# A change to a kernel

A Trainium2 kernel in raw Bass. Each change is traced through the code before it is run; then its result is given, and at the end why.

## The inputs

The reference program's inputs, by name, type and shape:

~~~text
x: float32 [32, 64, 1024]
cond_128: float32 [32, 128]
L0_cond_W0: float32 [128, 128]
L0_cond_b0: float32 [128]
L0_cond_W1: float32 [128, 128]
L0_cond_b1: float32 [128]
L0_cond_W2: float32 [128, 8]
L0_cond_b2: float32 [8]
L0_cond_weight: float32 [8, 64, 64, 1]
L0_cond_bias_k: float32 [8, 64]
L0_ffn_W_base: float32 [1024, 1024]
L0_ffn_gate_W: float32 [8, 1024]
L0_ffn_A: float32 [8, 8, 1024]
L0_ffn_B: float32 [8, 1024, 8]
~~~

## The kernel

This version passes the check below.

~~~python
import concourse.bass as bass
from concourse import mybir
from contextlib import ExitStack
F32 = mybir.dt.float32
F32R = mybir.dt.float32r
U32 = mybir.dt.uint32
I32 = mybir.dt.int32
ACT = mybir.ActivationFunctionType
ALU = mybir.AluOpType
AX = mybir.AxisListType
P = 128
BATCH, CH, D = 32, 64, 1024
TOK = BATCH * CH
TILES = TOK // P
PAIRS = TILES // 2
KC = D // P
K = 8
E, R = 8, 8
ER = E * R
SCALING = 2.0
HID = 128
GZ = E + ER
OG = P // K
NG = CH // OG
G = 3
WIDTH = [364, 366, 366]
FIRST = [0, 364, 730]
NCOL = GZ + D
assert sum(WIDTH) == NCOL
SKIP = [GZ, 0, 0]
OUT0 = [0, WIDTH[0] - GZ, WIDTH[0] - GZ + WIDTH[1]]
OUTN = [WIDTH[0] - GZ, WIDTH[1], WIDTH[2]]
C_EMB, C_W0, C_W1, C_W2 = 0, 32, 160, 288
C_B0, C_B1, C_B2 = 296, 297, 298
C_MLP = 306
C_BK = 306
C_WL = C_BK + P
C_ALL = C_WL + NG * P
PC = 2
PIECES = G * KC // PC
PER_G = KC // PC
def build(nc, x, xt, wext, bt, small, out):
    x_t = x.rearrange("b c h -> (b c) h").rearrange("(t p) h -> t p h", p=P)
    out_t = out.rearrange("b c h -> (b c) h").rearrange("(t p) h -> t p h", p=P)
    with ExitStack() as ctx:
        def sb(name, shape, dt=F32):
            return ctx.enter_context(nc.sbuf_tensor(name, shape, dt))
        def ps(name):
            return ctx.enter_context(nc.psum_tensor(name, [P, 512], F32))
        def sem(name):
            return ctx.enter_context(nc.semaphore(name))
        w_raw = sb("w_raw", [P, KC * NCOL])
        w_hi = sb("w_hi", [P, KC * NCOL], F32R)
        w_lo = sb("w_lo", [P, KC * NCOL], F32R)
        fold = sb("fold", [P, PC * max(WIDTH)])
        w_part = sb("w_part", [P, NCOL])
        w_sum = sb("w_sum", [P, NCOL])
        b_hi = sb("b_hi", [P, D], F32R)
        b_lo = sb("b_lo", [P, D], F32R)
        xt_raw = sb("xt_raw", [P, 2, D])
        xt_hi = sb("xt_hi", [P, 2, D], F32R)
        xt_lo = sb("xt_lo", [P, 2, D], F32R)
        x_nat = sb("x_nat", [P, 2, D])
        z_hi = sb("z_hi", [P, NCOL], F32R)
        z_lo = sb("z_lo", [P, NCOL], F32R)
        out_sb = sb("out_sb", [P, 2, D])
        agg = sb("agg", [P, TILES, CH])
        blk_hi = sb("blk_hi", [P, 2, P], F32R)
        blk_lo = sb("blk_lo", [P, 2, P], F32R)
        bias = sb("bias", [P, TILES])
        par = sb("par", [P, C_ALL])
        act_g = sb("act_g", [P, 2, BATCH])
        ones = sb("ones", [P, P])
        att_max = sb("att_max", [BATCH, 1])
        att_exp = sb("att_exp", [BATCH, K])
        att_sum = sb("att_sum", [BATCH, 1])
        att_inv = sb("att_inv", [BATCH, 1])
        att_rep = sb("att_rep", [BATCH, OG, K])
        att_t = sb("att_t", [P, BATCH])
        att_diag = sb("att_diag", [P, OG, BATCH])
        ident32 = sb("ident32", [BATCH, BATCH])
        group_mask = sb("group_mask", [P, OG])
        ident = sb("ident", [P, P])
        ident_r = sb("ident_r", [P, P], F32R)
        expert_i = sb("expert_i", [P, E], I32)
        expert_no = sb("expert_no", [P, E])
        logits = sb("logits", [P, E])
        z_a = sb("z_a", [P, ER])
        top = sb("top", [P, 8])
        top_at = sb("top_at", [P, 8], U32)
        onehot = sb("onehot", [P, 2, E])
        ratio = sb("ratio", [P, 1])
        denom = sb("denom", [P, 1])
        weight = sb("weight", [P, 2])
        gate_a = sb("gate_a", [P, E])
        gate = sb("gate", [P, E])
        lora = sb("lora", [P, ER])
        lora_split = sb("lora_split", [P, 2, ER], F32R)
        lora_t = sb("lora_t", [P, P], F32R)
        z_ps = [ps(f"z_ps{g}") for g in range(G)]
        o_ps = [ps(f"o_ps{g}") for g in range(G)]
        t_ps = ps("t_ps")
        s_ps = ps("s_ps")
        mlp_loaded = sem("mlp_loaded")
        par_loaded = sem("par_loaded")
        bt_loaded = sem("bt_loaded")
        xt_loaded = [sem("xt_loaded_even"), sem("xt_loaded_odd")]
        xn_loaded = [sem("xn_loaded_even"), sem("xn_loaded_odd")]
        w_loaded = [sem(f"w_loaded{n}") for n in range(PIECES)]
        out_stored = [sem("out_stored_even"), sem("out_stored_odd")]
        consts = sem("consts")
        zeros_ready = sem("zeros_ready")
        expert_ready = sem("expert_ready")
        ident_ready = sem("ident_ready")
        mlp_mm = sem("mlp_mm")
        mlp_g = sem("mlp_g")
        att_step = sem("att_step")
        att_exped = sem("att_exped")
        att_mm = sem("att_mm")
        diag_ready = sem("diag_ready")
        bias_mm = sem("bias_mm")
        bias_ready = sem("bias_ready")
        agg_mm = sem("agg_mm")
        agg_ready = sem("agg_ready")
        w_hi_ready = sem("w_hi_ready")
        w_lo_ready = sem("w_lo_ready")
        fold_step = sem("fold_step")
        fold_g2 = sem("fold_g2")
        sum_mm = sem("sum_mm")
        sum_ready = sem("sum_ready")
        b_hi_ready = sem("b_hi_ready")
        b_lo_ready = sem("b_lo_ready")
        x_hi_ready = sem("x_hi_ready")
        x_lo_ready = sem("x_lo_ready")
        x_biased = sem("x_biased")
        z_done = sem("z_done")
        z_hi_ready = sem("z_hi_ready")
        z_lo_ready = sem("z_lo_ready")
        blk_hi_ready = sem("blk_hi_ready")
        blk_lo_ready = sem("blk_lo_ready")
        o_done = sem("o_done")
        gate_step = sem("gate_step")
        ratio_ready = sem("ratio_ready")
        lora_t_mm = sem("lora_t_mm")
        lora_t_ready = sem("lora_t_ready")
        main_done = sem("main_done")
        evacuated = sem("evacuated")
        GATE_STEPS = 13
        def w_cols(w, g, k):
            at = KC * FIRST[g] + k * WIDTH[g]
            return w[:, at:at + WIDTH[g]]
        def piece(w, n):
            g, q = n // PER_G, n % PER_G
            at = KC * FIRST[g] + q * PC * WIDTH[g]
            return w[:, at:at + PC * WIDTH[g]]
        def z_cols(z, g):
            return z[:, FIRST[g]:FIRST[g] + WIDTH[g]]
        block = ctx.enter_context(nc.Block())
        @block.sync
        def _(sp):
            def load_xt(t, parity):
                sp.dma_start(xt_raw[:, parity, :], xt[t]).then_inc(xt_loaded[parity], 16)
            def load_xn(t, parity):
                sp.dma_start(x_nat[:, parity, :], x_t[t]).then_inc(xn_loaded[parity], 16)
            sp.dma_start(par[:, 0:C_MLP], small[:, 0:C_MLP]).then_inc(mlp_loaded, 16)
            load_xt(0, 0)
            for n in range(PIECES):
                sp.dma_start(piece(w_raw, n), piece(wext, n)).then_inc(w_loaded[n], 16)
                if n == 1:
                    sp.dma_start(par[:, C_MLP:C_ALL], small[:, C_MLP:C_ALL]).then_inc(par_loaded, 16)
                if n == 7:
                    load_xt(1, 1)
            for half in range(2):
                sp.dma_start(out_sb[half * ER:(half + 1) * ER, 0, :], bt).then_inc(bt_loaded, 16)
            load_xn(0, 0)
            load_xn(1, 1)
            def step(j, parity, load=True):
                t = 2 * j + parity
                if load:
                    sp.wait_ge(x_lo_ready, t)
                    load_xt(t + 1, 1 - parity)
                sp.wait_ge(evacuated, G * t)
                sp.dma_start(out_t[t - 1], out_sb[:, 1 - parity, :]).then_inc(out_stored[1 - parity], 16)
                if load:
                    load_xn(t + 1, 1 - parity)
            step(0, 1)
            with sp.Fori(1, PAIRS - 1) as j:
                step(j, 0)
                step(j, 1)
            step(PAIRS - 1, 0)
            step(PAIRS - 1, 1, load=False)
            for g in range(G):
                sp.wait_ge(evacuated, G * (TILES - 1) + g + 1)
                cols = slice(OUT0[g], OUT0[g] + OUTN[g])
                sp.dma_start(out_t[TILES - 1][:, cols], out_sb[:, 1, cols]).then_inc(out_stored[1], 16)
            sp.wait_ge(out_stored[0], PAIRS * 16)
            sp.wait_ge(out_stored[1], (PAIRS - 1 + G) * 16)
        @block.gpsimd
        def _(pool):
            nc.gpsimd.memset(ones[:, :], 1.0).then_inc(consts, 1)
            nc.gpsimd.memset(ident32[:, :], 0.0).then_inc(consts, 1)
            nc.gpsimd.memset(group_mask[:, :], 1.0).then_inc(consts, 1)
            nc.gpsimd.memset(ident[:, :], 0.0).then_inc(consts, 1)
            nc.gpsimd.memset(blk_hi[:, :, :].bitcast(U32), 0).then_inc(zeros_ready, 1)
            nc.gpsimd.memset(blk_lo[:, :, :].bitcast(U32), 0).then_inc(zeros_ready, 1)
            pool.wait_ge(consts, 4)
            nc.gpsimd.affine_select(out=ident32[:, :], in_=ident32[:, :], compare_op=ALU.not_equal, fill=1.0,
                                    base=0, pattern=[[-1, BATCH]], channel_multiplier=1).then_inc(consts, 1)
            nc.gpsimd.affine_select(out=group_mask[:, :], in_=group_mask[:, :], compare_op=ALU.is_ge, fill=0.0,
                                    base=0, pattern=[[-K, OG]], channel_multiplier=1).then_inc(consts, 1)
            pool.wait_ge(consts, 6)
            nc.gpsimd.affine_select(out=group_mask[:, :], in_=group_mask[:, :], compare_op=ALU.is_ge, fill=0.0,
                                    base=K - 1, pattern=[[K, OG]], channel_multiplier=-1).then_inc(consts, 1)
            nc.gpsimd.affine_select(out=ident[:, :], in_=ident[:, :], compare_op=ALU.not_equal, fill=1.0,
                                    base=0, pattern=[[-1, P]], channel_multiplier=1).then_inc(consts, 1)
            nc.gpsimd.iota(expert_i[:, :], pattern=[[1, E]], base=0, channel_multiplier=0).then_inc(consts, 1)
            pool.wait_ge(consts, 9)
            nc.gpsimd.tensor_copy(expert_no[:, :], expert_i[:, :]).then_inc(expert_ready, 1)
            def x_low(t, parity):
                pool.wait_ge(x_hi_ready, t + 1)
                nc.gpsimd.tensor_tensor(xt_lo[:, parity, :], xt_raw[:, parity, :],
                                        xt_hi[:, parity, :].bitcast(F32), ALU.subtract).then_inc(x_lo_ready, 1)
            def fold_group(g):
                width = PC * WIDTH[g]
                n0 = PER_G * g
                pool.wait_ge(w_loaded[n0], 16)
                for q in range(1, PER_G):
                    pool.wait_ge(w_loaded[n0 + q], 16)
                    if q > 1:
                        pool.wait_ge(fold_step, n0 + q - 1)
                    nc.gpsimd.tensor_tensor(fold[:, 0:width], piece(w_raw, n0) if q == 1 else fold[:, 0:width],
                                            piece(w_raw, n0 + q), ALU.add).then_inc(fold_step, 1)
                pool.wait_ge(fold_step, n0 + PER_G - 1)
                nc.gpsimd.tensor_tensor(z_cols(w_part, g), fold[:, 0:WIDTH[g]], fold[:, WIDTH[g]:width],
                                        ALU.add).then_inc(fold_step, 1)
            def step(j, parity):
                t = 2 * j + parity
                x_low(t + 1, 1 - parity)
            x_low(0, 0)
            fold_group(0)
            x_low(1, 1)
            fold_group(1)
            step(0, 1)
            with pool.Fori(1, PAIRS - 1) as j:
                step(j, 0)
                step(j, 1)
            step(PAIRS - 1, 0)
        @block.scalar
        def _(act):
            def x_high(j, parity, first=False):
                t = 2 * j + parity
                act.wait_ge(xt_loaded[parity], (j + 1) * 16)
                if not first:
                    act.wait_ge(z_done, G * (t - 1))
                nc.scalar.activation(xt_hi[:, parity, :], xt_raw[:, parity, :], ACT.Copy).then_inc(x_hi_ready, 1)
            def w_high(n):
                act.wait_ge(w_loaded[n], 16)
                nc.scalar.activation(piece(w_hi, n), piece(w_raw, n), ACT.Copy).then_inc(w_hi_ready, 1)
            def z_high(t, g, first=False):
                act.wait_ge(z_done, G * t + g + 1)
                if not first:
                    act.wait_ge(o_done, G * (t - 1) + g + 1)
                nc.scalar.activation(z_cols(z_hi, g), z_ps[g][:, 0:WIDTH[g]], ACT.Copy).then_inc(z_hi_ready, 1)
            def block_high(t, parity, first=False):
                if not first:
                    act.wait_ge(o_done, G * (t - 1))
                for s in range(2):
                    rows = slice(CH * s, CH * (s + 1))
                    nc.scalar.activation(blk_hi[rows, parity, rows],
                                         agg[rows, bass.ds(t, 1), :].rearrange("p t c -> p (t c)"),
                                         ACT.Copy).then_inc(blk_hi_ready, 1)
            def sum_copy(g):
                act.wait_ge(sum_mm, g + 1)
                nc.scalar.activation(z_cols(w_sum, g), s_ps[:, 0:WIDTH[g]], ACT.Copy).then_inc(sum_ready, 1)
            def step(j, parity, last=False):
                t = 2 * j + parity
                z_high(t - 1, 2)
                act.wait_ge(lora_t_mm, t)
                nc.scalar.activation(lora_t[:, :], t_ps[:, 0:P], ACT.Copy).then_inc(lora_t_ready, 1)
                if not last:
                    x_high(j + parity, 1 - parity)
                z_high(t, 0)
                block_high(t, parity)
                z_high(t, 1)
                ratio_exp(t)
            def ratio_exp(t):
                act.wait_ge(gate_step, GATE_STEPS * t + 3)
                nc.scalar.activation(ratio[:, 0:1], top[:, 0:1], ACT.Exp, bias=top[:, 1:2],
                                     scale=-1.0).then_inc(ratio_ready, 1)
            nc.scalar.preload_act_table(ACT.Gelu)
            act.wait_ge(mlp_loaded, 16)
            for layer, at in ((0, C_B0), (1, C_B1)):
                act.wait_ge(mlp_mm, layer + 1)
                nc.scalar.activation(act_g[:, layer, :], s_ps[:, BATCH * layer:BATCH * (layer + 1)], ACT.Gelu,
                                     bias=par[:, at:at + 1]).then_inc(mlp_g, 1)
            nc.scalar.preload_act_table(ACT.Exp)
            act.wait_ge(att_step, 1)
            nc.scalar.activation(att_exp[:, :], s_ps[0:BATCH, 64:64 + K], ACT.Exp, bias=att_max[:, 0:1],
                                 accum_out=att_sum[:, 0:1]).then_inc(att_exped, 1)
            x_high(0, 0, first=True)
            for n in range(PER_G + 1):
                w_high(n)
            for g in range(NG):
                act.wait_ge(agg_mm, g + 1)
                src = (o_ps + [t_ps])[g][0:CH, :].rearrange("p (o t s) -> p t o s", o=OG, s=2)[:, :, :, 0]
                nc.scalar.activation(agg[0:CH, :, OG * g:OG * (g + 1)], src, ACT.Copy).then_inc(agg_ready, 1)
                w_high(PER_G + 1 + g)
            act.wait_ge(zeros_ready, 2)
            act.wait_ge(agg_ready, 2 * NG)
            block_high(0, 0, first=True)
            z_high(0, 0, first=True)
            sum_copy(0)
            x_high(0, 1, first=True)
            for n in range(2 * PER_G + 1, PIECES):
                w_high(n)
            z_high(0, 1, first=True)
            act.wait_ge(consts, 8)
            nc.scalar.activation(ident_r[:, :], ident[:, :], ACT.Copy).then_inc(ident_ready, 1)
            ratio_exp(0)
            act.wait_ge(bt_loaded, 32)
            nc.scalar.activation(b_hi[:, :], out_sb[:, 0, :], ACT.Copy).then_inc(b_hi_ready, 1)
            z_high(0, 2, first=True)
            act.wait_ge(lora_t_mm, 1)
            nc.scalar.activation(lora_t[:, :], t_ps[:, 0:P], ACT.Copy).then_inc(lora_t_ready, 1)
            sum_copy(1)
            sum_copy(2)
            x_high(1, 0)
            z_high(1, 0)
            block_high(1, 1, first=True)
            z_high(1, 1)
            ratio_exp(1)
            with act.Fori(1, PAIRS - 1) as j:
                step(j, 0)
                step(j, 1)
            step(PAIRS - 1, 0)
            step(PAIRS - 1, 1, last=True)
            z_high(TILES - 1, 2)
            act.wait_ge(lora_t_mm, TILES)
            nc.scalar.activation(lora_t[:, :], t_ps[:, 0:P], ACT.Copy).then_inc(lora_t_ready, 1)
        @block.vector
        def _(dve):
            def w_low(n):
                dve.wait_ge(w_hi_ready, n + 1)
                nc.vector.tensor_tensor(piece(w_lo, n), piece(w_raw, n), piece(w_hi, n).bitcast(F32),
                                        ALU.subtract).then_inc(w_lo_ready, 1)
            def z_low(t, g):
                dve.wait_ge(z_hi_ready, G * t + g + 1)
                nc.vector.tensor_tensor(z_cols(z_lo, g), z_ps[g][:, 0:WIDTH[g]], z_cols(z_hi, g).bitcast(F32),
                                        ALU.subtract).then_inc(z_lo_ready, 1)
            def block_low(t, parity):
                dve.wait_ge(blk_hi_ready, 2 * t + 2)
                for s in range(2):
                    rows = slice(CH * s, CH * (s + 1))
                    nc.vector.tensor_tensor(blk_lo[rows, parity, rows],
                                            agg[rows, bass.ds(t, 1), :].rearrange("p t c -> p (t c)"),
                                            blk_hi[rows, parity, rows].bitcast(F32),
                                            ALU.subtract).then_inc(blk_lo_ready, 1)
            def x_bias(j, parity):
                t = 2 * j + parity
                dve.wait_ge(xn_loaded[parity], (j + 1) * 16)
                nc.vector.scalar_tensor_tensor(x_nat[:, parity, :], w_sum[:, GZ:NCOL], bias[:, bass.ds(t, 1)],
                                               x_nat[:, parity, :], ALU.mult, ALU.add).then_inc(x_biased, 1)
            def gating(t, first=False):
                base = GATE_STEPS * t
                dve.wait_ge(o_done, G * t + 1)
                nc.vector.scalar_tensor_tensor(logits[:, :], w_sum[:, 0:E], bias[:, bass.ds(t, 1)],
                                               o_ps[0][:, 0:E], ALU.mult, ALU.add).then_inc(gate_step, 1)
                dve.wait_ge(gate_step, base + 1)
                nc.vector.scalar_tensor_tensor(z_a[:, :], w_sum[:, E:GZ], bias[:, bass.ds(t, 1)],
                                               o_ps[0][:, E:GZ], ALU.mult, ALU.add).then_inc(gate_step, 1)
                nc.vector.max(top[:, :], logits[:, :]).then_inc(gate_step, 1)
                dve.wait_ge(ratio_ready, t + 1)
                nc.vector.tensor_scalar(denom[:, :], ratio[:, :], 1.0, 1.0 / SCALING,
                                        ALU.add, ALU.mult).then_inc(gate_step, 1)
                nc.vector.max_index(top_at[:, :], top[:, :], logits[:, :]).then_inc(gate_step, 1)
                dve.wait_ge(gate_step, base + 4)
                nc.vector.reciprocal(weight[:, 0:1], denom[:, :]).then_inc(gate_step, 1)
                dve.wait_ge(gate_step, base + 5)
                nc.vector.tensor_tensor(onehot[:, :, :], expert_no[:, None, :].to_broadcast([P, 2, E]),
                                        top_at[:, 0:2, None].to_broadcast([P, 2, E]),
                                        ALU.is_equal).then_inc(gate_step, 1)
                dve.wait_ge(gate_step, base + 6)
                nc.vector.tensor_tensor(weight[:, 1:2], weight[:, 0:1], ratio[:, :],
                                        ALU.mult).then_inc(gate_step, 1)
                dve.wait_ge(gate_step, base + 7)
                nc.vector.tensor_scalar(gate_a[:, :], onehot[:, 0, :], weight[:, 0:1], None,
                                        ALU.mult).then_inc(gate_step, 1)
                dve.wait_ge(gate_step, base + 9)
                nc.vector.scalar_tensor_tensor(gate[:, :], onehot[:, 1, :], weight[:, 1:2], gate_a[:, :],
                                               ALU.mult, ALU.add).then_inc(gate_step, 1)
                dve.wait_ge(gate_step, base + 10)
                nc.vector.tensor_tensor(lora[:, :].rearrange("p (e r) -> p e r", r=R),
                                        z_a[:, :].rearrange("p (e r) -> p e r", r=R),
                                        gate[:, :, None].to_broadcast([P, E, R]),
                                        ALU.mult).then_inc(gate_step, 1)
                dve.wait_ge(gate_step, base + 11)
                nc.vector.tensor_copy(lora_split[:, 0, :], lora[:, :]).then_inc(gate_step, 1)
                dve.wait_ge(gate_step, base + 12)
                nc.vector.tensor_tensor(lora_split[:, 1, :], lora[:, :], lora_split[:, 0, :].bitcast(F32),
                                        ALU.subtract).then_inc(gate_step, 1)
            def add_out(j, parity, first=False):
                t = 2 * j + parity
                dve.wait_ge(x_biased, t + 1)
                if not first:
                    dve.wait_ge(out_stored[parity], j * 16)
                for g in range(G):
                    cols = slice(OUT0[g], OUT0[g] + OUTN[g])
                    dve.wait_ge(main_done, G * t + g + 1)
                    nc.vector.tensor_tensor(out_sb[:, parity, cols], o_ps[g][:, SKIP[g]:SKIP[g] + OUTN[g]],
                                            x_nat[:, parity, cols], ALU.add).then_inc(evacuated, 1)
            def step(j, parity, early=False):
                t = 2 * j + parity
                z_low(t - 1, 2)
                x_bias(j, parity)
                z_low(t, 0)
                add_out(j - 1 + parity, 1 - parity, first=early)
                block_low(t, parity)
                z_low(t, 1)
                gating(t)
            dve.wait_ge(mlp_mm, 3)
            nc.vector.tensor_reduce(att_max[:, 0:1], s_ps[0:BATCH, 64:64 + K], AX.X, ALU.max,
                                    negate=True).then_inc(att_step, 1)
            dve.wait_ge(att_exped, 1)
            nc.vector.reciprocal(att_inv[:, :], att_sum[:, :]).then_inc(att_step, 1)
            dve.wait_ge(att_step, 2)
            nc.vector.tensor_scalar(att_rep[:, :, :], att_exp[:, None, :].to_broadcast([BATCH, OG, K]),
                                    att_inv[:, 0:1], None, ALU.mult).then_inc(att_step, 1)
            dve.wait_ge(att_mm, 1)
            nc.vector.tensor_copy(att_t[:, :], s_ps[:, 96:96 + BATCH]).then_inc(att_step, 1)
            dve.wait_ge(att_step, 4)
            dve.wait_ge(consts, 7)
            nc.vector.tensor_tensor(att_diag[:, :, :], group_mask[:, :, None].to_broadcast([P, OG, BATCH]),
                                    att_t[:, None, :].to_broadcast([P, OG, BATCH]),
                                    ALU.mult).then_inc(diag_ready, 1)
            for n in range(PER_G):
                w_low(n)
            dve.wait_ge(bias_mm, 1)
            for s in range(2):
                rows = slice(CH * s, CH * (s + 1))
                src = s_ps[rows, 128:128 + BATCH].rearrange("p (t s) -> p t s", s=2)[:, :, s]
                nc.vector.tensor_copy(bias[rows, :], src).then_inc(bias_ready, 1)
            for g in range(NG):
                dve.wait_ge(agg_mm, g + 1)
                src = (o_ps + [t_ps])[g][CH:P, :].rearrange("p (o t s) -> p t o s", o=OG, s=2)[:, :, :, 1]
                nc.vector.tensor_copy(agg[CH:P, :, OG * g:OG * (g + 1)], src).then_inc(agg_ready, 1)
                w_low(PER_G + g)
            block_low(0, 0)
            z_low(0, 0)
            for n in range(2 * PER_G, PIECES):
                w_low(n)
            z_low(0, 1)
            dve.wait_ge(expert_ready, 1)
            dve.wait_ge(bias_ready, 2)
            dve.wait_ge(sum_ready, 1)
            gating(0)
            g = G - 1
            nc.vector.tensor_reduce(z_cols(w_part, g),
                                    w_raw[:, KC * FIRST[g]:KC * NCOL].rearrange("p (k n) -> p n k", k=KC),
                                    AX.X, ALU.add).then_inc(fold_g2, 1)
            dve.wait_ge(b_hi_ready, 1)
            nc.vector.tensor_tensor(b_lo[:, :], out_sb[:, 0, :], b_hi[:, :].bitcast(F32),
                                    ALU.subtract).then_inc(b_lo_ready, 1)
            z_low(0, 2)
            dve.wait_ge(sum_ready, G)
            x_bias(0, 0)
            z_low(1, 0)
            add_out(0, 0, first=True)
            x_bias(0, 1)
            block_low(1, 1)
            z_low(1, 1)
            gating(1)
            step(1, 0, early=True)
            step(1, 1)
            with dve.Fori(2, PAIRS) as j:
                step(j, 0)
                step(j, 1)
            z_low(TILES - 1, 2)
            add_out(PAIRS - 1, 1)
        @block.tensor
        def _(pe):
            def z_group(t, parity, g, chunks=range(KC), by_piece=False, first=False):
                if not first:
                    pe.wait_ge(z_lo_ready, G * (t - 1) + g + 1)
                for k in chunks:
                    if by_piece and k % PC == 0:
                        pe.wait_ge(w_hi_ready, PER_G * g + k // PC + 1)
                        pe.wait_ge(w_lo_ready, PER_G * g + k // PC + 1)
                    hi = xt_hi[:, parity, k * P:(k + 1) * P]
                    lo = xt_lo[:, parity, k * P:(k + 1) * P]
                    dst = z_ps[g][:, 0:WIDTH[g]]
                    nc.tensor.matmul(dst, hi, w_cols(w_hi, g, k), start=(k == 0), stop=False)
                    nc.tensor.matmul(dst, hi, w_cols(w_lo, g, k), start=False, stop=False)
                    last = nc.tensor.matmul(dst, lo, w_cols(w_hi, g, k), start=False, stop=(k == KC - 1))
                if k == KC - 1:
                    last.then_inc(z_done, 1)
            def o_group(t, parity, g, first=False):
                pe.wait_ge(z_lo_ready, G * t + g + 1)
                if g == 0:
                    pe.wait_ge(blk_lo_ready, 2 * (t + 1))
                if not first:
                    pe.wait_ge(evacuated, G * (t - 1) + g + 1)
                dst = o_ps[g][:, 0:WIDTH[g]]
                nc.tensor.matmul(dst, blk_hi[:, parity, :], z_cols(z_hi, g), start=True, stop=False,
                                 skip_group_check=True)
                nc.tensor.matmul(dst, blk_hi[:, parity, :], z_cols(z_lo, g), start=False, stop=False,
                                 skip_group_check=True)
                nc.tensor.matmul(dst, blk_lo[:, parity, :], z_cols(z_hi, g), start=False, stop=False,
                                 skip_group_check=True).then_inc(o_done, 1)
            def lora_groups(t, groups=range(G)):
                pe.wait_ge(lora_t_ready, t + 1)
                for g in groups:
                    cols = slice(OUT0[g], OUT0[g] + OUTN[g])
                    dst = o_ps[g][:, SKIP[g]:SKIP[g] + OUTN[g]]
                    nc.tensor.matmul(dst, lora_t[:, :], b_hi[:, cols], start=False, stop=False,
                                     skip_group_check=True)
                    nc.tensor.matmul(dst, lora_t[:, :], b_lo[:, cols], start=False, stop=True,
                                     skip_group_check=True).then_inc(main_done, 1)
            def transpose_lora(t):
                pe.wait_ge(gate_step, GATE_STEPS * (t + 1))
                nc.tensor.matmul(t_ps[:, 0:P], lora_split[:, :, :].rearrange("p a c -> p (a c)"), ident_r[:, :],
                                 start=True, stop=True).then_inc(lora_t_mm, 1)
            def step(j, parity):
                t = 2 * j + parity
                pe.wait_ge(x_lo_ready, t + 1)
                z_group(t, parity, 0)
                o_group(t - 1, 1 - parity, 2)
                lora_groups(t - 1)
                z_group(t, parity, 1)
                o_group(t, parity, 0)
                z_group(t, parity, 2)
                o_group(t, parity, 1)
                transpose_lora(t)
            def row_sums(g):
                if g > 0:
                    pe.wait_ge(sum_ready, g)
                nc.tensor.matmul(s_ps[:, 0:WIDTH[g]], ones[:, :], z_cols(w_part, g),
                                 start=True, stop=True).then_inc(sum_mm, 1)
            pe.wait_ge(mlp_loaded, 16)
            nc.tensor.matmul(s_ps[:, 0:BATCH], par[:, C_W0:C_W0 + HID], par[:, C_EMB:C_EMB + BATCH],
                             start=True, stop=True).then_inc(mlp_mm, 1)
            pe.wait_ge(mlp_g, 1)
            nc.tensor.matmul(s_ps[:, BATCH:2 * BATCH], par[:, C_W1:C_W1 + HID], act_g[:, 0, :],
                             start=True, stop=True).then_inc(mlp_mm, 1)
            pe.wait_ge(mlp_g, 2)
            pe.wait_ge(consts, 1)
            nc.tensor.matmul(s_ps[0:BATCH, 64:64 + K], act_g[:, 1, :], par[:, C_W2:C_W2 + K],
                             start=True, stop=False)
            nc.tensor.matmul(s_ps[0:BATCH, 64:64 + K], ones[0:1, 0:BATCH], par[0:1, C_B2:C_B2 + K],
                             start=False, stop=True).then_inc(mlp_mm, 1)
            pe.wait_ge(att_step, 3)
            pe.wait_ge(consts, 5)
            nc.tensor.matmul(s_ps[:, 96:96 + BATCH], att_rep[:, :, :].rearrange("b o k -> b (o k)"),
                             ident32[:, :], start=True, stop=True).then_inc(att_mm, 1)
            pe.wait_ge(x_lo_ready, 1)
            z_group(0, 0, 0, by_piece=True, first=True)
            pe.wait_ge(att_step, 4)
            pe.wait_ge(par_loaded, 16)
            nc.tensor.matmul(s_ps[:, 128:128 + BATCH], par[0:K, C_BK:C_BK + P], att_t[0:K, :],
                             start=True, stop=True).then_inc(bias_mm, 1)
            pe.wait_ge(diag_ready, 1)
            for g in range(NG):
                nc.tensor.matmul((o_ps + [t_ps])[g][:, :], par[:, C_WL + P * g:C_WL + P * (g + 1)],
                                 att_diag[:, :, :].rearrange("p o b -> p (o b)"),
                                 start=True, stop=True).then_inc(agg_mm, 1)
            pe.wait_ge(fold_step, PER_G)
            pe.wait_ge(bias_ready, 2)
            row_sums(0)
            z_group(0, 0, 1, by_piece=True, first=True)
            pe.wait_ge(agg_ready, 2 * NG)
            o_group(0, 0, 0, first=True)
            z_group(0, 0, 2, by_piece=True, first=True)
            o_group(0, 0, 1, first=True)
            pe.wait_ge(ident_ready, 1)
            transpose_lora(0)
            pe.wait_ge(x_lo_ready, 2)
            z_group(1, 1, 0)
            o_group(0, 0, 2, first=True)
            pe.wait_ge(b_lo_ready, 1)
            lora_groups(0)
            pe.wait_ge(fold_step, 2 * PER_G)
            row_sums(1)
            pe.wait_ge(fold_g2, 1)
            row_sums(2)
            z_group(1, 1, 1)
            o_group(1, 1, 0)
            z_group(1, 1, 2)
            o_group(1, 1, 1)
            transpose_lora(1)
            with pe.Fori(1, PAIRS) as j:
                step(j, 0)
                step(j, 1)
            lora_groups(TILES - 1, groups=range(G - 1))
            o_group(TILES - 1, 1, G - 1)
            lora_groups(TILES - 1, groups=range(G - 1, G))
def kernel(**inputs):
    import numpy as np
    import concourse.bacc as bacc
    from concourse import mybir as mb
    from concourse.bass_utils import run_bass_kernel_spmd
    a = {k: np.asarray(v) for k, v in inputs.items()}
    wt = np.concatenate([a["L0_ffn_gate_W"], a["L0_ffn_A"].reshape(ER, D), a["L0_ffn_W_base"]], axis=0).T
    wt = wt.reshape(KC, P, NCOL).transpose(1, 0, 2)
    wext = np.concatenate([wt[:, :, f:f + n].reshape(P, KC * n) for f, n in zip(FIRST, WIDTH)], axis=1)
    bt = a["L0_ffn_B"].transpose(0, 2, 1).reshape(ER, D)
    small = np.zeros((P, C_ALL), np.float32)
    small[:, C_EMB:C_EMB + BATCH] = a["cond_128"].T
    small[:, C_W0:C_W0 + HID] = a["L0_cond_W0"]
    small[:, C_W1:C_W1 + HID] = a["L0_cond_W1"]
    small[:, C_W2:C_W2 + K] = a["L0_cond_W2"]
    small[:, C_B0] = a["L0_cond_b0"]
    small[:, C_B1] = a["L0_cond_b1"]
    small[0, C_B2:C_B2 + K] = a["L0_cond_b2"]
    for s in range(2):
        small[0:K, C_BK + CH * s:C_BK + CH * (s + 1)] = a["L0_cond_bias_k"]
    wl = a["L0_cond_weight"].reshape(K, NG, OG, CH).transpose(2, 0, 1, 3)
    wl = wl.reshape(P, NG, 1, CH)
    small[:, C_WL:C_ALL] = np.concatenate([wl, wl], axis=2).reshape(P, NG * P)
    xt = a["x"].reshape(TILES, P, KC, P).transpose(0, 3, 2, 1).reshape(TILES, P, D)
    nc = bacc.Bacc("TRN2", target_bir_lowering=False, num_devices=1)
    arrays = {"x_in": a["x"], "xt_in": xt, "wext_in": wext, "bt_in": bt, "small_in": small}
    arrays = {k: np.ascontiguousarray(v) for k, v in arrays.items()}
    aps = [nc.dram_tensor(k, v.shape, mb.dt.from_np(v.dtype), kind="ExternalInput").ap() for k, v in arrays.items()]
    out = nc.dram_tensor("out_0", (BATCH, CH, D), mb.dt.float32, kind="ExternalOutput").ap()
    build(nc, *aps, out)
    r = run_bass_kernel_spmd(nc, [arrays], core_ids=[0])
    return r.results[0]["out_0"]
~~~

## The check

Each version is built for the chip and then run in the instruction-level simulator with its race detector on. The run must end, and the outputs must be finite and agree with the reference within bounds. A version can fail by a data race, a semaphore race, a deadlock, NaN or inf, wrong values, a read of memory that it has not written, or a refusal by the build. The simulator fills memory that was never written with NaN and refuses most reads of bytes that still belong to an earlier tile.

## Change 1, to the kernel above

~~~diff
--- before.py
+++ after.py
@@ -54,6 +54,8 @@
         w_lo = sb("w_lo", [P, KC * NCOL], F32R)
         fold = sb("fold", [P, PC * max(WIDTH)])
         w_part = sb("w_part", [P, NCOL])
+        part_hi = sb("part_hi", [P, NCOL], F32R)
+        part_lo = sb("part_lo", [P, NCOL], F32R)
         w_sum = sb("w_sum", [P, NCOL])
         b_hi = sb("b_hi", [P, D], F32R)
         b_lo = sb("b_lo", [P, D], F32R)
@@ -70,7 +72,8 @@
         bias = sb("bias", [P, TILES])
         par = sb("par", [P, C_ALL])
         act_g = sb("act_g", [P, 2, BATCH])
-        ones = sb("ones", [P, P])
+        ones = sb("ones", [1, BATCH])
+        ones_r = sb("ones_r", [P, P], F32R)
         att_max = sb("att_max", [BATCH, 1])
         att_exp = sb("att_exp", [BATCH, K])
         att_sum = sb("att_sum", [BATCH, 1])
@@ -125,7 +128,8 @@
         w_hi_ready = sem("w_hi_ready")
         w_lo_ready = sem("w_lo_ready")
         fold_step = sem("fold_step")
-        fold_g2 = sem("fold_g2")
+        part_hi_ready = sem("part_hi_ready")
+        part_lo_ready = sem("part_lo_ready")
         sum_mm = sem("sum_mm")
         sum_ready = sem("sum_ready")
         b_hi_ready = sem("b_hi_ready")
@@ -166,9 +170,9 @@
             load_xt(0, 0)
             for n in range(PIECES):
                 sp.dma_start(piece(w_raw, n), piece(wext, n)).then_inc(w_loaded[n], 16)
-                if n == 1:
+                if n == PER_G - 1:
                     sp.dma_start(par[:, C_MLP:C_ALL], small[:, C_MLP:C_ALL]).then_inc(par_loaded, 16)
-                if n == 7:
+                if n == 2 * PER_G - 1:
                     load_xt(1, 1)
             for half in range(2):
                 sp.dma_start(out_sb[half * ER:(half + 1) * ER, 0, :], bt).then_inc(bt_loaded, 16)
@@ -198,6 +202,7 @@
         @block.gpsimd
         def _(pool):
             nc.gpsimd.memset(ones[:, :], 1.0).then_inc(consts, 1)
+            nc.gpsimd.memset(ones_r[:, :].bitcast(F32), 1.0).then_inc(zeros_ready, 1)
             nc.gpsimd.memset(ident32[:, :], 0.0).then_inc(consts, 1)
             nc.gpsimd.memset(group_mask[:, :], 1.0).then_inc(consts, 1)
             nc.gpsimd.memset(ident[:, :], 0.0).then_inc(consts, 1)
@@ -233,13 +238,14 @@
                 pool.wait_ge(fold_step, n0 + PER_G - 1)
                 nc.gpsimd.tensor_tensor(z_cols(w_part, g), fold[:, 0:WIDTH[g]], fold[:, WIDTH[g]:width],
                                         ALU.add).then_inc(fold_step, 1)
+                pool.wait_ge(part_hi_ready, g + 1)
+                nc.gpsimd.tensor_tensor(z_cols(part_lo, g), z_cols(w_part, g), z_cols(part_hi, g).bitcast(F32),
+                                        ALU.subtract).then_inc(part_lo_ready, 1)
             def step(j, parity):
                 t = 2 * j + parity
                 x_low(t + 1, 1 - parity)
-            x_low(0, 0)
-            fold_group(0)
-            x_low(1, 1)
-            fold_group(1)
+            for g in range(G):
+                fold_group(g)
             step(0, 1)
             with pool.Fori(1, PAIRS - 1) as j:
                 step(j, 0)
@@ -269,6 +275,9 @@
                     nc.scalar.activation(blk_hi[rows, parity, rows],
                                          agg[rows, bass.ds(t, 1), :].rearrange("p t c -> p (t c)"),
                                          ACT.Copy).then_inc(blk_hi_ready, 1)
+            def part_high(g):
+                act.wait_ge(fold_step, PER_G * (g + 1))
+                nc.scalar.activation(z_cols(part_hi, g), z_cols(w_part, g), ACT.Copy).then_inc(part_hi_ready, 1)
             def sum_copy(g):
                 act.wait_ge(sum_mm, g + 1)
                 nc.scalar.activation(z_cols(w_sum, g), s_ps[:, 0:WIDTH[g]], ACT.Copy).then_inc(sum_ready, 1)
@@ -294,26 +303,30 @@
                 nc.scalar.activation(act_g[:, layer, :], s_ps[:, BATCH * layer:BATCH * (layer + 1)], ACT.Gelu,
                                      bias=par[:, at:at + 1]).then_inc(mlp_g, 1)
             nc.scalar.preload_act_table(ACT.Exp)
+            w_high(1)
             act.wait_ge(att_step, 1)
             nc.scalar.activation(att_exp[:, :], s_ps[0:BATCH, 64:64 + K], ACT.Exp, bias=att_max[:, 0:1],
                                  accum_out=att_sum[:, 0:1]).then_inc(att_exped, 1)
-            x_high(0, 0, first=True)
-            for n in range(PER_G + 1):
-                w_high(n)
+            w_high(2)
+            w_high(3)
+            z_high(0, 0, first=True)
             for g in range(NG):
                 act.wait_ge(agg_mm, g + 1)
                 src = (o_ps + [t_ps])[g][0:CH, :].rearrange("p (o t s) -> p t o s", o=OG, s=2)[:, :, :, 0]
                 nc.scalar.activation(agg[0:CH, :, OG * g:OG * (g + 1)], src, ACT.Copy).then_inc(agg_ready, 1)
-                w_high(PER_G + 1 + g)
-            act.wait_ge(zeros_ready, 2)
+                w_high(PER_G + g)
+                if g == 1:
+                    part_high(0)
+            act.wait_ge(zeros_ready, 3)
             act.wait_ge(agg_ready, 2 * NG)
             block_high(0, 0, first=True)
-            z_high(0, 0, first=True)
             sum_copy(0)
             x_high(0, 1, first=True)
-            for n in range(2 * PER_G + 1, PIECES):
+            for n in range(2 * PER_G, PIECES):
                 w_high(n)
-            z_high(0, 1, first=True)
+                if n == 2 * PER_G + 1:
+                    z_high(0, 1, first=True)
+            part_high(1)
             act.wait_ge(consts, 8)
             nc.scalar.activation(ident_r[:, :], ident[:, :], ACT.Copy).then_inc(ident_ready, 1)
             ratio_exp(0)
@@ -323,9 +336,10 @@
             act.wait_ge(lora_t_mm, 1)
             nc.scalar.activation(lora_t[:, :], t_ps[:, 0:P], ACT.Copy).then_inc(lora_t_ready, 1)
             sum_copy(1)
+            x_high(1, 0)
+            part_high(2)
+            z_high(1, 0)
             sum_copy(2)
-            x_high(1, 0)
-            z_high(1, 0)
             block_high(1, 1, first=True)
             z_high(1, 1)
             ratio_exp(1)
@@ -339,6 +353,10 @@
             nc.scalar.activation(lora_t[:, :], t_ps[:, 0:P], ACT.Copy).then_inc(lora_t_ready, 1)
         @block.vector
         def _(dve):
+            def x_low(t, parity):
+                dve.wait_ge(x_hi_ready, t + 1)
+                nc.vector.tensor_tensor(xt_lo[:, parity, :], xt_raw[:, parity, :],
+                                        xt_hi[:, parity, :].bitcast(F32), ALU.subtract).then_inc(x_lo_ready, 1)
             def w_low(n):
                 dve.wait_ge(w_hi_ready, n + 1)
                 nc.vector.tensor_tensor(piece(w_lo, n), piece(w_raw, n), piece(w_hi, n).bitcast(F32),
@@ -417,14 +435,22 @@
                 block_low(t, parity)
                 z_low(t, 1)
                 gating(t)
+            dve.wait_ge(xt_loaded[0], 16)
+            nc.vector.tensor_copy(xt_hi[:, 0, :], xt_raw[:, 0, :]).then_inc(x_hi_ready, 1)
+            x_low(0, 0)
+            dve.wait_ge(w_loaded[0], 16)
+            nc.vector.tensor_copy(piece(w_hi, 0), piece(w_raw, 0)).then_inc(w_hi_ready, 1)
+            w_low(0)
             dve.wait_ge(mlp_mm, 3)
             nc.vector.tensor_reduce(att_max[:, 0:1], s_ps[0:BATCH, 64:64 + K], AX.X, ALU.max,
                                     negate=True).then_inc(att_step, 1)
+            w_low(1)
             dve.wait_ge(att_exped, 1)
             nc.vector.reciprocal(att_inv[:, :], att_sum[:, :]).then_inc(att_step, 1)
             dve.wait_ge(att_step, 2)
             nc.vector.tensor_scalar(att_rep[:, :, :], att_exp[:, None, :].to_broadcast([BATCH, OG, K]),
                                     att_inv[:, 0:1], None, ALU.mult).then_inc(att_step, 1)
+            w_low(2)
             dve.wait_ge(att_mm, 1)
             nc.vector.tensor_copy(att_t[:, :], s_ps[:, 96:96 + BATCH]).then_inc(att_step, 1)
             dve.wait_ge(att_step, 4)
@@ -432,38 +458,35 @@
             nc.vector.tensor_tensor(att_diag[:, :, :], group_mask[:, :, None].to_broadcast([P, OG, BATCH]),
                                     att_t[:, None, :].to_broadcast([P, OG, BATCH]),
                                     ALU.mult).then_inc(diag_ready, 1)
-            for n in range(PER_G):
-                w_low(n)
+            w_low(3)
             dve.wait_ge(bias_mm, 1)
             for s in range(2):
                 rows = slice(CH * s, CH * (s + 1))
                 src = s_ps[rows, 128:128 + BATCH].rearrange("p (t s) -> p t s", s=2)[:, :, s]
                 nc.vector.tensor_copy(bias[rows, :], src).then_inc(bias_ready, 1)
+            z_low(0, 0)
             for g in range(NG):
                 dve.wait_ge(agg_mm, g + 1)
                 src = (o_ps + [t_ps])[g][CH:P, :].rearrange("p (o t s) -> p t o s", o=OG, s=2)[:, :, :, 1]
                 nc.vector.tensor_copy(agg[CH:P, :, OG * g:OG * (g + 1)], src).then_inc(agg_ready, 1)
                 w_low(PER_G + g)
             block_low(0, 0)
-            z_low(0, 0)
+            x_low(1, 1)
             for n in range(2 * PER_G, PIECES):
                 w_low(n)
-            z_low(0, 1)
+                if n == 2 * PER_G + 1:
+                    z_low(0, 1)
             dve.wait_ge(expert_ready, 1)
             dve.wait_ge(bias_ready, 2)
             dve.wait_ge(sum_ready, 1)
             gating(0)
-            g = G - 1
-            nc.vector.tensor_reduce(z_cols(w_part, g),
-                                    w_raw[:, KC * FIRST[g]:KC * NCOL].rearrange("p (k n) -> p n k", k=KC),
-                                    AX.X, ALU.add).then_inc(fold_g2, 1)
             dve.wait_ge(b_hi_ready, 1)
             nc.vector.tensor_tensor(b_lo[:, :], out_sb[:, 0, :], b_hi[:, :].bitcast(F32),
                                     ALU.subtract).then_inc(b_lo_ready, 1)
             z_low(0, 2)
+            z_low(1, 0)
             dve.wait_ge(sum_ready, G)
             x_bias(0, 0)
-            z_low(1, 0)
             add_out(0, 0, first=True)
             x_bias(0, 1)
             block_low(1, 1)
@@ -533,8 +556,10 @@
             def row_sums(g):
                 if g > 0:
                     pe.wait_ge(sum_ready, g)
-                nc.tensor.matmul(s_ps[:, 0:WIDTH[g]], ones[:, :], z_cols(w_part, g),
-                                 start=True, stop=True).then_inc(sum_mm, 1)
+                pe.wait_ge(part_lo_ready, g + 1)
+                nc.tensor.matmul(s_ps[:, 0:WIDTH[g]], ones_r[:, :], z_cols(part_hi, g), start=True, stop=False)
+                nc.tensor.matmul(s_ps[:, 0:WIDTH[g]], ones_r[:, :], z_cols(part_lo, g),
+                                 start=False, stop=True).then_inc(sum_mm, 1)
             pe.wait_ge(mlp_loaded, 16)
             nc.tensor.matmul(s_ps[:, 0:BATCH], par[:, C_W0:C_W0 + HID], par[:, C_EMB:C_EMB + BATCH],
                              start=True, stop=True).then_inc(mlp_mm, 1)
@@ -545,14 +570,15 @@
             pe.wait_ge(consts, 1)
             nc.tensor.matmul(s_ps[0:BATCH, 64:64 + K], act_g[:, 1, :], par[:, C_W2:C_W2 + K],
                              start=True, stop=False)
-            nc.tensor.matmul(s_ps[0:BATCH, 64:64 + K], ones[0:1, 0:BATCH], par[0:1, C_B2:C_B2 + K],
+            nc.tensor.matmul(s_ps[0:BATCH, 64:64 + K], ones[:, :], par[0:1, C_B2:C_B2 + K],
                              start=False, stop=True).then_inc(mlp_mm, 1)
+            pe.wait_ge(x_lo_ready, 1)
+            z_group(0, 0, 0, chunks=range(PC), by_piece=True, first=True)
             pe.wait_ge(att_step, 3)
             pe.wait_ge(consts, 5)
             nc.tensor.matmul(s_ps[:, 96:96 + BATCH], att_rep[:, :, :].rearrange("b o k -> b (o k)"),
                              ident32[:, :], start=True, stop=True).then_inc(att_mm, 1)
-            pe.wait_ge(x_lo_ready, 1)
-            z_group(0, 0, 0, by_piece=True, first=True)
+            z_group(0, 0, 0, chunks=range(PC, KC), by_piece=True, first=True)
             pe.wait_ge(att_step, 4)
             pe.wait_ge(par_loaded, 16)
             nc.tensor.matmul(s_ps[:, 128:128 + BATCH], par[0:K, C_BK:C_BK + P], att_t[0:K, :],
@@ -562,8 +588,8 @@
                 nc.tensor.matmul((o_ps + [t_ps])[g][:, :], par[:, C_WL + P * g:C_WL + P * (g + 1)],
                                  att_diag[:, :, :].rearrange("p o b -> p (o b)"),
                                  start=True, stop=True).then_inc(agg_mm, 1)
-            pe.wait_ge(fold_step, PER_G)
             pe.wait_ge(bias_ready, 2)
+            pe.wait_ge(zeros_ready, 1)
             row_sums(0)
             z_group(0, 0, 1, by_piece=True, first=True)
             pe.wait_ge(agg_ready, 2 * NG)
@@ -572,26 +598,37 @@
             o_group(0, 0, 1, first=True)
             pe.wait_ge(ident_ready, 1)
             transpose_lora(0)
+            row_sums(1)
             pe.wait_ge(x_lo_ready, 2)
             z_group(1, 1, 0)
             o_group(0, 0, 2, first=True)
             pe.wait_ge(b_lo_ready, 1)
             lora_groups(0)
-            pe.wait_ge(fold_step, 2 * PER_G)
-            row_sums(1)
-            pe.wait_ge(fold_g2, 1)
             row_sums(2)
             z_group(1, 1, 1)
             o_group(1, 1, 0)
             z_group(1, 1, 2)
             o_group(1, 1, 1)
             transpose_lora(1)
-            with pe.Fori(1, PAIRS) as j:
+            with pe.Fori(1, PAIRS - 1) as j:
                 step(j, 0)
                 step(j, 1)
-            lora_groups(TILES - 1, groups=range(G - 1))
-            o_group(TILES - 1, 1, G - 1)
-            lora_groups(TILES - 1, groups=range(G - 1, G))
+            step(PAIRS - 1, 0)
+            t = TILES - 1
+            pe.wait_ge(x_lo_ready, t + 1)
+            z_group(t, 1, 0)
+            o_group(t - 1, 0, 2)
+            lora_groups(t - 1)
+            z_group(t, 1, 1, chunks=range(KC // 2))
+            o_group(t, 1, 0)
+            z_group(t, 1, 1, chunks=range(KC // 2, KC), first=True)
+            z_group(t, 1, 2, chunks=range(KC // 2))
+            o_group(t, 1, 1)
+            transpose_lora(t)
+            z_group(t, 1, 2, chunks=range(KC // 2, KC), first=True)
+            lora_groups(t, groups=range(G - 1))
+            o_group(t, 1, G - 1)
+            lora_groups(t, groups=range(G - 1, G))
 def kernel(**inputs):
     import numpy as np
     import concourse.bacc as bacc
~~~

### Trace

1. The diff in order.
- New SBUF `part_hi`, `part_lo` (F32R), `ones_r` [P,P]; `ones` shrinks to [1,32].
- `fold_g2` goes; `part_hi_ready`, `part_lo_ready` arrive.
- SP: the second `par` load moves to n == 3. The `load_xt(1, 1)` condition is still n == 7.
- Pool: `ones_r` memset increments `zeros_ready`; `fold_group` adds a `part_lo` subtract and now runs for g = 0..2; the first two `x_low` leave.
- ACT: `part_high`; `x_high(0,0)` and `w_high(0)` leave; `w_high(1)` comes before the attention exp; z_high and sum_copy are reordered; `zeros_ready` waits for 3.
- DVE: the t=0 x copy, `x_low(0,0)`, the piece 0 copy and `w_low(0)` come first; `x_low(1,1)` is added; the g=2 reduce leaves.
- PE: two-matmul `row_sums`, a split of `z_group(0,0,0)`, moved row sums, an unrolled last pair with split groups.

2. Space. The passing code holds three w buffers of 35072 bytes (105216). Then fold 2928, w_part and w_sum 8768, b 8192, x buffers 32768, z 8768, out 8192, agg 4096, blk 2048 and par 3784 give 184760. Small tensors add about 6 KiB, and the new pair adds 8768. That is near 200000 bytes, under the roughly 208 KiB the Trainium skill's SBUF page calls usable. Closed.

3. `ones` and `ones_r`. The bias matmul reads `ones[:, :]`, [1,32], against `par[0:1, ...]`: K=1, same shape as before. It waits `consts` 1, whose first increment is the `ones` memset. `ones_r` is written through an F32 bitcast and increments `zeros_ready` first, before blk_hi and blk_lo on the same Pool queue, so PE's wait for 1 names it. 1.0 needs no rounding. ACT's wait rises to 3, matching three memsets. Closed.

4. `fold_group`. For g=0, fold_step reaches 3 over q=1..3, then 4 with `w_part`. `part_high(0)` waits 4, `part_hi_ready` becomes 1, and Pool writes `part_lo`. For g=1 the first write of `fold` follows the `part_hi_ready` wait, which follows fold_step 4, so the old read of `fold` is complete. For g=2, counts 9..12; `part_high(2)` waits 12. Each wait has a single producer engine. `row_sums(g)` waits `part_lo_ready` g+1, which covers part_hi too.

5. Could the new order deadlock? PE issues agg matmuls, then `row_sums(0)`. That needs part_high(0), placed after ACT's agg copy g=1, which needs only agg_mm 2. `row_sums(1)` needs part_high(1), after w_high(11) and z_high(0,1), whose z_done 2 precedes it on PE. part_high(2) follows sum_copy(1) and x_high(1,0) (z_done 3). `row_sums(2)` needs part_lo 3, and ACT's z_high(1,0) needs z_done 4, issued earlier on PE. DVE's z_low(1,0) needs only that ACT copy. No cycle.

6. `x_hi_ready` and `x_lo_ready` now have two producers each. DVE's first x_hi increment precedes `x_low(0,0)`, then x_lo_ready 1, PE's z_group, z_done 1, ACT's z_high(0,0), and only then ACT's x_high(0,1). So no ACT increment can meet DVE's wait for 1. For x_lo, Pool's x_low(2) waits x_hi_ready 3, made by ACT after lora_t_mm 1, which follows gating(0), which is behind DVE's x_low(1,1). These are ordered by chains.

7. `w_hi_ready` also gains two producers. DVE runs:
`nc.vector.tensor_copy(piece(w_hi, 0), piece(w_raw, 0)).then_inc(w_hi_ready, 1)` and then `w_low(0)`, which does `dve.wait_ge(w_hi_ready, 1)`.
ACT runs `w_high(1)` right after the Exp table preload: `act.wait_ge(w_loaded[1], 16)`, then an increment of the same `w_hi_ready`. Is ACT's increment ordered behind DVE's?

8. What ACT has waited for by then: mlp_loaded 16, mlp_mm 1, mlp_mm 2, w_loaded[1] 16. mlp_mm 1 and 2 come from PE after mlp_loaded and mlp_g 1, and mlp_g is ACT's own. w_loaded[1] comes from an SP DMA issued without a wait. None of these includes a DVE instruction. On the other side DVE waits xt_loaded[0] and w_loaded[0], both from SP DMAs issued without a wait.

9. Counts on a bad schedule: piece 1 lands early, ACT's w_high(1) completes, w_hi_ready = 1. DVE's piece 0 copy is still in flight, and w_low(0)'s wait for 1 passes on ACT's increment. w_low(0) then subtracts `piece(w_hi, 0)` without its producer's completion. The Trainium skill's VectorE page says DRAIN does not make a same-engine read-after-write safe without a semaphore. On the usual schedule the copy may well come first, but nothing enforces it: the value 1 can come from either engine. By contrast w_high(2) sits behind att_step 1, which DVE produces after w_low(0) in its queue, and w_low(1) waits 2, needing both first increments.

10. PE's `pe.wait_ge(w_hi_ready, 1)` for piece 0 can also be met by ACT's increment; the w_lo_ready 1 wait follows it, but w_lo itself rests on the ambiguous wait. The older shared semaphore `agg_ready` is only waited at its full total of 8, so it has no such intermediate value.

11. Tail. z_group(15,1,1) first half k=0..3 starts the group in z_ps1, o_group(15,1,0) uses the o_ps0 bank, then k=4..7 ends z_ps1 and increments z_done. The z_ps2 split is alike. z_done still rises three per tile, and the halves keep start at k=0 and stop at k=7. transpose_lora(15) precedes lora_groups, and o_group(15,1,2) precedes its own lora group. Closed.

12. Weighing: arithmetic, counts and banks hold. The fault met first is the w_hi_ready wait for 1, reachable by either the DVE copy or ACT's w_high(1), unordered on every schedule by construction. A race detector should report it as a semaphore race; a data race on piece 0 of w_hi is the alternative wording. Forecast: semaphore race.

Verdict before the run: it fails with a semaphore race (chance of passing: 9 in 100).

### Result

The version failed with a semaphore race.

~~~text
SemaphoreRace: DVE (I-479) waits for semaphore $135 w_hi_ready >= 1, which can be met by DVE (I-477) (incremented it to 1) and also by Activation (I-229) (incremented it to 2): on hardware the wait may pass after either.
~~~

## Trying a fix

Steps 7 to 9 found this fault: I-479 is the wait in `w_low(0)`, I-477 DVE's piece 0 copy, I-229 ACT's `w_high(1)`, and $135 is `w_hi_ready`. ACT must wait for count 1 first, which also settles PE's wait in step 10.

~~~diff
--- before.py
+++ after.py
@@ -304,4 +304,5 @@
                                      bias=par[:, at:at + 1]).then_inc(mlp_g, 1)
             nc.scalar.preload_act_table(ACT.Exp)
+            act.wait_ge(w_hi_ready, 1)
             w_high(1)
             act.wait_ge(att_step, 1)
~~~

ACT's first increment now follows the DVE increment that the wait for 1 counts, so only the DVE copy can supply that value. The totals do not change. The DVE copy needs only `xt_loaded[0]` and `w_loaded[0]`, and nothing before it needs ACT, so the new wait closes no cycle. `x_hi_ready` and `x_lo_ready` already have ordered producers. The remaining risk is a fault elsewhere in the reordered start that this race hid. Chance of passing: 90 in 100.

The patched version passed the check.

The run confirms that the added wait removes the reported race and that no race, deadlock or wrong value shows behind it; the patched version was not run on a chip. It cures the fault. It gives up the overlap of `w_high(1)` with DVE's piece 0 copy; a separate semaphore for that copy would keep it. "needs only `xt_loaded[0]` and `w_loaded[0]`" omits `x_low(0, 0)`'s wait for `x_hi_ready` 1, which DVE itself supplies.

## Why change 1 failed

Between increments of 1, as here, a wait for at least a count names its producer only if each increment it did not count is ordered after the wait, or after the increments it counted. The message states the failing case: the wait may pass after either.

In the first kernel, ACT alone incremented `w_hi_ready`, in piece order.

A chip could be harmed if ACT's increment came first: the subtract could start with the copy unfinished. Not run here.

The trace in hindsight. Steps 7 to 9 decided it, and they hold. Recounted, the pieces, the `fold_step` values (9 to 12 for the last group), the `agg_ready` total of 8 and the 184760 bytes agree with the code. The failing run settled the doubt over `w_hi_ready` only. The patched version keeps the shared `x_hi_ready` and `x_lo_ready` and passes, which agrees with step 6; for `x_lo_ready`, its "These are ordered by chains" rests partly on DVE queue order. Step 10's second doubtful wait, PE's for `w_hi_ready` 1, stands unchanged in the patched version and is made safe by the same added wait.

To carry over. When a change makes a second engine increment a semaphore, by a moved or an added increment, check for each wait below the total whether the other engine's increment can supply that value first, listing what that engine has waited for.
